# A change to a kernel

A Trainium2 kernel in raw Bass for eight cores. Each change is traced through the code before it is run; then its result is given, and at the end why.

## The inputs

From the reference program:

~~~python
kernel_name = 'mk_seq_postln_d1_jaxref_1024_720e92'
def setup_inputs(seed: int = 0):
    np.random.seed(seed)
    _w = jnp.asarray
    def _L0_attn_setup():
        import jax, jax.numpy as jnp
        import numpy as np
        EPS_LAM = 1e-08
        LN_EPS = 1e-05
        def _linear_recurrence(lam, values):
            B, T, D = values.shape
            a = jnp.broadcast_to(lam[None, None, :], (B, T, D))
            def combine(e1, e2):
                a1, b1 = e1
                a2, b2 = e2
                return (a1 * a2, a2 * b1 + b2)
            _, h = jax.lax.associative_scan(combine, (a, values), axis=1)
            return h
        key = jax.random.key(seed)
        ks = jax.random.split(key, 8)
        B, T, D = (8, 8192, 1024)
        x = jax.random.normal(ks[0], (B, T, D), dtype=jnp.float32)
        log_lambda_raw = jax.random.normal(ks[1], (D,), dtype=jnp.float32) * 0.5 - 1.0
        Wb = jax.random.normal(ks[2], (D, D), dtype=jnp.float32) / np.sqrt(D)
        bb = jnp.zeros((D,), dtype=jnp.float32)
        Wc = jax.random.normal(ks[3], (D, D), dtype=jnp.float32) / np.sqrt(D)
        bc = jnp.zeros((D,), dtype=jnp.float32)
        gamma = jnp.ones((D,), dtype=jnp.float32)
        beta = jnp.zeros((D,), dtype=jnp.float32)
        return {'x': x, 'log_lambda_raw': log_lambda_raw, 'Wb': Wb, 'bb': bb, 'Wc': Wc, 'bc': bc, 'gamma': gamma, 'beta': beta}
    _L0_attn_in = _L0_attn_setup()
    def _L0_ffn_setup():
        import jax, jax.numpy as jnp
        import numpy as np
        INT8_MAX = 127.0
        def _absmax_scale(x, axes):
            amax = jnp.max(jnp.abs(x), axis=axes, keepdims=True)
            return jnp.maximum(amax, 1e-12) / INT8_MAX
        key = jax.random.key(seed)
        k1, k2 = jax.random.split(key)
        lhs = jax.random.normal(k1, (4, 8192, 1024), dtype=jnp.float32)
        rhs = jax.random.normal(k2, (1024, 1024), dtype=jnp.float32)
        return {'lhs': lhs, 'rhs': rhs}
    _L0_ffn_in = _L0_ffn_setup()
    _d = {
        "L0_attn_x": _L0_attn_in["x"],
        "L0_attn_log_lambda_raw": _L0_attn_in["log_lambda_raw"],
        "L0_attn_Wb": _L0_attn_in["Wb"],
        "L0_attn_bb": _L0_attn_in["bb"],
        "L0_attn_Wc": _L0_attn_in["Wc"],
        "L0_attn_bc": _L0_attn_in["bc"],
        "L0_attn_gamma": _L0_attn_in["gamma"],
        "L0_attn_beta": _L0_attn_in["beta"],
        "L0_ffn_rhs": _L0_ffn_in["rhs"],
    }
    _x0 = _d["L0_attn_x"]
    _d["L0_attn_x"] = jax.random.normal(jax.random.fold_in(jax.random.key(seed), 1), (8, 8192, 1024), dtype=_x0.dtype)
    del _x0
    return _d
~~~

## The kernel

This version passes the check below.

~~~python
import contextlib
import numpy as np
import concourse.bass as bass
import concourse.mybir as mybir
from concourse.bass_utils import run_bass_kernel_spmd
F32 = mybir.dt.float32
BF16 = mybir.dt.bfloat16
AF = mybir.ActivationFunctionType
OP = mybir.AluOpType
AX = mybir.AxisListType
C23 = 12582912.0
C52 = 6755399441055744.0
LN_EPS = 1e-5
D = 1024
NDT = D // 128
CT = 256
def build_nc(T=8192):
    NT = T // 128
    NCH = T // CT
    NH = 2 * NCH
    nc = bass.Bass("TRN2", target_bir_lowering=False)
    xd = nc.dram_tensor("x", [T, D], F32, kind="ExternalInput")
    xTd = nc.dram_tensor("xT", [NH, 128, 4 * CT], F32, kind="ExternalInput")
    wbTd = nc.dram_tensor("wbT", [4, 128, NDT * 256], F32, kind="ExternalInput")
    wcTd = nc.dram_tensor("wcT", [D, D], F32, kind="ExternalInput")
    rhsTd = nc.dram_tensor("rhsT", [D, D], F32, kind="ExternalInput")
    lrd = nc.dram_tensor("lraw", [128, NDT], F32, kind="ExternalInput")
    bbd = nc.dram_tensor("bb", [128, NDT], F32, kind="ExternalInput")
    bcd = nc.dram_tensor("bc", [D], F32, kind="ExternalInput")
    gad = nc.dram_tensor("gamma", [D], F32, kind="ExternalInput")
    bed = nc.dram_tensor("beta", [D], F32, kind="ExternalInput")
    yd = nc.dram_tensor("y", [T, D], F32, kind="ExternalOutput")
    with contextlib.ExitStack() as stk:
        E = stk.enter_context
        def sbt(name, shape, dt=F32):
            return E(nc.sbuf_tensor(name, shape, dt))
        def sems(names):
            return [E(nc.semaphore(n)) for n in names.split()]
        wbh = sbt("wbh", [128, NDT * D], BF16)
        wbl = sbt("wbl", [128, NDT * D], BF16)
        wch = sbt("wch", [128, NDT * D], BF16)
        wcl = sbt("wcl", [128, NDT * D], BF16)
        qrs = sbt("qrs", [128, NDT * D], BF16)
        gam = sbt("gam", [128, D])
        bet = sbt("bet", [128, D])
        bcr = sbt("bcr", [128, D])
        csr = sbt("csr", [128, D])
        XT = [sbt(f"XT{i}", [128, 4 * CT]) for i in range(2)]
        xh = [sbt(f"xh{i}", [128, NDT * CT], BF16) for i in range(2)]
        xl = [sbt(f"xl{i}", [128, NDT * CT], BF16) for i in range(2)]
        gS = sbt("gS", [128, NDT * CT])
        hh = [sbt(f"hh{i}", [128, NDT * CT], BF16) for i in range(2)]
        hl = [sbt(f"hl{i}", [128, NDT * CT], BF16) for i in range(2)]
        pool = sbt("pool", [128, 11 * D])
        qb = [sbt(f"qb{i}", [128, D], BF16) for i in range(2)]
        qT = [sbt(f"qT{i}", [128, D], BF16) for i in range(2)]
        junk = sbt("junk", [128, D], BF16)
        idf = sbt("idf", [128, 128])
        idb = sbt("idb", [128, 128], BF16)
        small = sbt("small", [128, 64])
        stats = [sbt(f"stats{p}", [128, 32]) for p in range(4)]
        def pl(i, n=1):
            return pool[:, i * D:(i + n) * D]
        X = [pl(0), pl(1), pl(6), pl(7)]
        Z = [pl(2), pl(3), pl(8), pl(9)]
        Tb, Aq, Ab = pl(4), pl(5), pl(10)
        ST = [pl(2, 2), pl(4, 2), pl(6, 2), pl(8, 2)]
        RS = [pl(j) for j in (10, 4, 5, 6, 7, 8, 9, 10)]
        def col(o, w=1):
            return small[:, o:o + w]
        lamc, omc, bbc, nbb, csc, ics = (col(8 * j, 8) for j in range(6))
        wS, wN, cxc, i127, eps = (col(48 + j) for j in range(5))
        SCI = {nm: j for j, nm in enumerate(
            ("szn0", "szn1", "mu1", "be1", "sq1", "va1", "rs1", "sr1", "mu2", "be2", "sq2", "va2", "rs2",
             "nm2", "am", "sro", "ivs", "sr2", "mu3", "be3", "sq3", "va3", "rs3", "nm3"))}
        def sc(i, nm):
            o = SCI[nm]
            return stats[i % 4][:, o:o + 1]
        ps1 = [E(nc.psum_tensor(f"psa{i}", [128, 512], F32)) for i in range(3)]
        ps2 = [E(nc.psum_tensor(f"psb{i}", [128, 512], F32)) for i in range(2)]
        ps3 = [E(nc.psum_tensor(f"psc{i}", [128, 512], F32)) for i in range(2)]
        psq = E(nc.psum_tensor("psq", [128, D], BF16))
        ld_lam, ld_bb, ld_g, ld_be, ld_bc = sems("ld_lam ld_bb ld_g ld_be ld_bc")
        ld_wb = sems("ld_wb0 ld_wb1 ld_wb2 ld_wb3 ld_wb4")
        ld_wc = sems("ld_wc0 ld_wc1 ld_wc2 ld_wc3")
        ld_r = sems("ld_r0 ld_r1 ld_r2 ld_r3 ld_r4 ld_r5 ld_r6 ld_r7")
        ld_xT = sems("ld_xT0 ld_xT1")
        ld_x = sems("ld_x0 ld_x1 ld_x2 ld_x3")
        st_y = sems("st_y0 st_y1 st_y2 st_y3")
        g_iota, v_id, v_set, a_lam, v_om, a_wh, v_wl, a_ch, v_cl = sems(
            "g_iota v_id v_set a_lam v_om a_wh v_wl a_ch v_cl")
        v_bb, p_bc, v_bc = sems("v_bb p_bc v_bc")
        v_mx, v_cs, a_rA, g_rc, v_rr, p_rt, a_rt, p_cs, v_csr = sems("v_mx v_cs a_rA g_rc v_rr p_rt a_rt p_cs v_csr")
        a_xh, g_xl, p_m1, v_scan, a_hh, g_hl = sems("a_xh g_xl p_m1 v_scan a_hh g_hl")
        g_xc, g_xb, p_m2, v_z, v_s1, v_t, a_s1, v_r1 = sems("g_xc g_xb p_m2 v_z v_s1 v_t a_s1 v_r1")
        v_s2, a_s2, a_nm2, a_n2, v_am, a_A, v_q, p_tq, a_qT = sems("v_s2 a_s2 a_nm2 a_n2 v_am a_A v_q p_tq a_qT")
        p_m3, v_t3, v_r2, v_s3, a_s3, a_nm3, a_y = sems("p_m3 v_t3 v_r2 v_s3 a_s3 a_nm3 a_y")
        def quarter(w, n, k0=0, k1=NDT):
            return w[:].rearrange("p (k f) -> p k f", k=NDT)[:, k0:k1, n * 256:(n + 1) * 256]
        def stq(n, k0=0, k1=NDT):
            return ST[n].rearrange("p (k f) -> p k f", k=NDT)[:, k0:k1, :]
        def wrow(w, k):
            return w[:, k * D:(k + 1) * D]
        def strow(k):
            return ST[k // 2][:, (k % 2) * D:(k % 2 + 1) * D]
        with nc.Block() as blk:
            @blk.sync
            def _(e):
                def load_xT(m):
                    if m >= 2:
                        e.wait_ge(a_xh, m - 1)
                        e.wait_ge(g_xl, m - 1)
                    e.dma_start(XT[m % 2][:], xTd.ap()[m]).then_inc(ld_xT[m % 2], 16)
                def load_x(i):
                    if i >= 4:
                        e.wait_ge(v_r1, i - 3)
                    e.dma_start(X[i % 4], bass.AP(xd, i * 128 * D, [[D, 128], [1, D]])).then_inc(ld_x[i % 4], 16)
                def load_wc(n):
                    e.wait_ge(v_wl, n + 1)
                    e.dma_start(ST[n].rearrange("p (k f) -> p k f", k=2),
                                bass.AP(wcTd, n * 256 * D, [[D, 128], [128 * D, 2], [1, D]])).then_inc(ld_wc[n], 16)
                def load_r(j):
                    if j == 7:
                        e.wait_ge(v_rr, 1)
                    elif j:
                        e.wait_ge(v_cl, (4, 4, 6, 6, 8, 8)[j - 1])
                    e.dma_start(RS[j], bass.AP(rhsTd, j * 128 * D, [[D, 128], [1, D]])).then_inc(ld_r[j], 16)
                load_xT(0)
                e.dma_start(ST[0][:, 0:1024], wbTd.ap()[0, :, 0:1024]).then_inc(ld_wb[0], 16)
                e.dma_start(ST[0][:, 1024:2048], wbTd.ap()[0, :, 1024:2048]).then_inc(ld_wb[4], 16)
                load_xT(1)
                for n in range(1, 4):
                    e.dma_start(ST[n], wbTd.ap()[n]).then_inc(ld_wb[n], 16)
                load_xT(2)
                load_xT(3)
                for n in range(4):
                    load_wc(n)
                load_r(0)
                e.dma_start(bcr[:], bass.AP(bcd, 0, [[0, 128], [1, D]])).then_inc(ld_bc, 16)
                load_x(0)
                for j in range(1, 4):
                    load_r(j)
                e.dma_start(bet[:], bass.AP(bed, 0, [[0, 128], [1, D]])).then_inc(ld_be, 16)
                e.dma_start(gam[:], bass.AP(gad, 0, [[0, 128], [1, D]])).then_inc(ld_g, 16)
                load_x(1)
                load_xT(4)
                for j in range(4, 8):
                    load_r(j)
                load_xT(5)
                for i in range(2, 4):
                    e.wait_ge(v_rr, i + 2)
                    load_x(i)
                for s in range(NT + 3):
                    if s + 6 < NH:
                        load_xT(s + 6)
                    if 4 <= s + 2 < NT:
                        load_x(s + 2)
                    if 0 <= s - 2 < NT:
                        i = s - 2
                        e.wait_ge(a_y, i + 1)
                        e.dma_start(bass.AP(yd, i * 128 * D, [[D, 128], [1, D]]), Z[i % 4]).then_inc(st_y[i % 4], 16)
                for r in range(4):
                    e.wait_ge(st_y[r], 16 * (NT // 4))
            @blk.gpsimd
            def _(e):
                e.iota(idf[:], [[1, 128]], channel_multiplier=0,
                       allow_small_or_imprecise_dtypes=True).then_inc(g_iota, 1)
                e.iota(junk[:, 0:128], [[0, 128]], channel_multiplier=1,
                       allow_small_or_imprecise_dtypes=True).then_inc(g_iota, 1)
                def x_lo(m):
                    c, h = m // 2, m % 2
                    e.wait_ge(a_xh, m + 1)
                    if c >= 2:
                        e.wait_ge(p_m1, 4 * (c - 2) + 4)
                    e.tensor_tensor(xl[c & 1][:, h * 1024:(h + 1) * 1024], XT[m % 2][:],
                                    xh[c & 1][:, h * 1024:(h + 1) * 1024], OP.subtract).then_inc(g_xl, 1)
                def rhs_clip(j):
                    e.wait_ge(a_rA, j + 1)
                    e.tensor_scalar(RS[j], RS[j], cxc, 127.0, OP.subtract, OP.min).then_inc(g_rc, 1)
                def x_rows(i):
                    e.wait_ge(ld_x[i % 4], 16 * (i // 4 + 1))
                    if i < 2:
                        e.wait_ge(v_bc, 2)
                        e.wait_ge(v_cl, 2)
                    elif i < 4:
                        e.wait_ge(v_rr, i + 4)
                    if i >= 4:
                        e.wait_ge(st_y[i % 4], 16 * (i // 4))
                    e.tensor_tensor(Z[i % 4], X[i % 4], bcr[:], OP.add).then_inc(g_xc, 1)
                    e.wait_ge(g_xc, i + 1)
                    if i == 0:
                        e.wait_ge(ld_be, 16)
                    e.tensor_tensor(X[i % 4], X[i % 4], bet[:], OP.add).then_inc(g_xb, 1)
                def h_lo(m):
                    c, h = m // 2, m % 2
                    e.wait_ge(a_hh, m + 1)
                    if c >= 2:
                        e.wait_ge(p_m2, 4 * c - 4)
                    e.tensor_tensor(hl[c & 1][:, h * 1024:(h + 1) * 1024], gS[:, h * 1024:(h + 1) * 1024],
                                    hh[c & 1][:, h * 1024:(h + 1) * 1024], OP.subtract).then_inc(g_hl, 1)
                x_lo(0)
                x_lo(1)
                for s in range(-2, NT):
                    if s == 0:
                        rhs_clip(0)
                        rhs_clip(1)
                    if s == 1:
                        rhs_clip(4)
                    if s == 2:
                        rhs_clip(7)
                    if 0 <= s < NT:
                        x_rows(s)
                    if s == 0:
                        rhs_clip(2)
                    if s + 4 < NH:
                        x_lo(s + 4)
                    if s == 1:
                        rhs_clip(5)
                    if s + 2 < NH:
                        h_lo(s + 2)
                    if s == 0:
                        rhs_clip(3)
                    if s == 1:
                        rhs_clip(6)
            @blk.tensor
            def _(e):
                def mm1(c, g):
                    p, n = c & 1, 4 * c + g
                    b = n % 3
                    if g == 0:
                        e.wait_ge(a_xh, 2 * c + 1)
                    if n >= 3:
                        e.wait_ge(v_scan, 2 * (n - 3) + 2)
                    idx = 0
                    for t, (wt, xt) in enumerate(((wbh, xh), (wbl, xh), (wbh, xl))):
                        if t == 1 and c == 0:
                            e.wait_ge(v_wl, g + 1)
                        if t == 2 and g == 0:
                            e.wait_ge(g_xl, 2 * c + 2)
                        for kk in range(NDT):
                            if t == 0 and kk % 4 == 0 and c == 0:
                                e.wait_ge(a_wh, 1 + kk // 4 if g == 0 else g + 2)
                            if t == 0 and kk == 4 and g == 0:
                                e.wait_ge(a_xh, 2 * c + 2)
                            for jo in range(2):
                                j = 2 * g + jo
                                ins = e.matmul(ps1[b][:, jo * CT:(jo + 1) * CT],
                                               wt[:, kk * D + j * 128: kk * D + (j + 1) * 128],
                                               xt[p][:, kk * CT:(kk + 1) * CT],
                                               start=(idx == 0), stop=(idx == 47))
                                idx += 1
                    ins.then_inc(p_m1, 1)
                def bias_row():
                    e.wait_ge(v_bb, 2)
                    for h in range(2):
                        idx = 0
                        for t, (bt, wt) in enumerate(((qT[0], wch), (qT[1], wch), (qT[0], wcl))):
                            for kk in range(NDT):
                                if h == 0 and t == 0:
                                    e.wait_ge(a_ch, kk + 1)
                                if h == 0 and t == 2:
                                    e.wait_ge(v_cl, kk + 1)
                                ins = e.matmul(ps3[h][:], bt[:, kk * 128:(kk + 1) * 128],
                                               wt[:, kk * D + h * 512: kk * D + (h + 1) * 512],
                                               start=(idx == 0), stop=(idx == 23))
                                idx += 1
                        ins.then_inc(p_bc, 1)
                def rhs_T(j):
                    e.wait_ge(v_rr, j + 1)
                    if j:
                        e.wait_ge(a_rt, j)
                    else:
                        e.wait_ge(v_id, 2)
                    for kk in range(NDT):
                        ins = e.transpose(psq[:, kk * 128:(kk + 1) * 128],
                                          qT[j % 2][:, kk * 128:(kk + 1) * 128], idb[:])
                    ins.then_inc(p_rt, 1)
                def scale_row():
                    e.wait_ge(v_cs, 16)
                    e.wait_ge(v_bc, 2)
                    for j in range(NDT):
                        ins = e.transpose(ps3[j // 4][:, (j % 4) * 128:(j % 4 + 1) * 128],
                                          csc[:, j:j + 1].broadcast_to([128, 128]), idf[:])
                    ins.then_inc(p_cs, 1)
                def mm2(i, h):
                    c = i // 2
                    p, to = c & 1, (i % 2) * 128
                    if i:
                        e.wait_ge(v_z, 2 * (i - 1) + h + 1)
                    if h == 0:
                        e.wait_ge(a_hh, 2 * c + 2)
                    idx = 0
                    for t, (ht, wt) in enumerate(((hh, wch), (hh, wcl), (hl, wch))):
                        if t == 2 and h == 0:
                            e.wait_ge(g_hl, 2 * c + 2)
                        for kk in range(NDT):
                            ins = e.matmul(ps2[h][:], ht[p][:, kk * CT + to: kk * CT + to + 128],
                                           wt[:, kk * D + h * 512: kk * D + (h + 1) * 512],
                                           start=(idx == 0), stop=(idx == 23))
                            idx += 1
                    ins.then_inc(p_m2, 1)
                def tq(i):
                    if i == 0:
                        e.wait_ge(a_rt, 8)
                    else:
                        e.wait_ge(a_qT, i)
                    e.wait_ge(v_q, i + 1)
                    for kk in range(NDT):
                        ins = e.transpose(psq[:, kk * 128:(kk + 1) * 128],
                                          qb[i % 2][:, kk * 128:(kk + 1) * 128], idb[:])
                    ins.then_inc(p_tq, 1)
                def mm3(i, h):
                    if i == 0:
                        e.wait_ge(v_csr, h + 1)
                    else:
                        e.wait_ge(v_t3, 2 * (i - 1) + h + 1)
                    e.wait_ge(a_qT, i + 1)
                    for kk in range(NDT):
                        ins = e.matmul(ps3[h][:], qT[i % 2][:, kk * 128:(kk + 1) * 128],
                                       qrs[:, kk * D + h * 512: kk * D + (h + 1) * 512],
                                       start=(kk == 0), stop=(kk == NDT - 1))
                    ins.then_inc(p_m3, 1)
                for s in range(-2, NT - 2):
                    if s > 2:
                        tq(s - 2)
                    c, h = (s + 2) // 2, s % 2
                    mm1(c, 2 * h)
                    if s == 1:
                        rhs_T(2)
                    if s == 2:
                        rhs_T(6)
                    mm1(c, 2 * h + 1)
                    if s == 1:
                        rhs_T(3)
                    if s == 2:
                        rhs_T(7)
                        scale_row()
                        tq(0)
                    if 0 <= s - 2:
                        mm3(s - 2, 0)
                        mm3(s - 2, 1)
                    if s == 0:
                        bias_row()
                    if 0 <= s:
                        mm2(s, 0)
                        if s < 2:
                            rhs_T(4 * s)
                        mm2(s, 1)
                        if s < 2:
                            rhs_T(4 * s + 1)
                for i in range(NT - 2, NT):
                    mm2(i, 0)
                    mm2(i, 1)
                for i in range(NT - 4, NT):
                    tq(i)
                    mm3(i, 0)
                    mm3(i, 1)
            @blk.vector
            def _(e):
                def w_lo(n):
                    e.wait_ge(a_wh, n + 2)
                    e.tensor_tensor(quarter(wbl, n), stq(n), quarter(wbh, n), OP.subtract).then_inc(v_wl, 1)
                def wc_lo(k):
                    e.wait_ge(a_ch, k + 1)
                    e.scalar_tensor_tensor(wrow(wcl, k), strow(k), omc[:, k:k + 1], wrow(wch, k),
                                           OP.mult, OP.subtract).then_inc(v_cl, 1)
                def rhs_max(j):
                    e.wait_ge(ld_r[j], 16)
                    e.tensor_reduce(csc[:, j:j + 1], RS[j], AX.X, OP.max,
                                    apply_absolute_value=True).then_inc(v_mx, 1)
                    e.wait_ge(v_mx, j + 1)
                    e.tensor_scalar(csc[:, j:j + 1], csc[:, j:j + 1], 1e-12, i127, OP.max, OP.mult).then_inc(v_cs, 1)
                    e.wait_ge(v_cs, 2 * j + 1)
                    e.reciprocal(ics[:, j:j + 1], csc[:, j:j + 1]).then_inc(v_cs, 1)
                def rhs_round(j):
                    e.wait_ge(g_rc, j + 1)
                    if j < 2:
                        e.wait_ge(p_bc, 2)
                    else:
                        e.wait_ge(p_rt, j - 1)
                    e.tensor_scalar(qT[j % 2][:], RS[j], -127.0, None, OP.max).then_inc(v_rr, 1)
                def scan(n):
                    c, g = n // 4, n % 4
                    e.wait_ge(p_m1, n + 1)
                    if c:
                        e.wait_ge(a_hh, 2 * (c - 1) + g // 2 + 1)
                        e.wait_ge(g_hl, 2 * (c - 1) + g // 2 + 1)
                        e.wait_ge(v_scan, 2 * (n - 4) + 2)
                    for jo in range(2):
                        j = 2 * g + jo
                        init = gS[:, j * CT + CT - 1: j * CT + CT] if c else nbb[:, j:j + 1]
                        e.tensor_tensor_scan(gS[:, j * CT:(j + 1) * CT],
                                             lamc[:, j:j + 1].broadcast_to([128, CT]),
                                             ps1[n % 3][:, jo * CT:(jo + 1) * CT],
                                             init, OP.mult, OP.add).then_inc(v_scan, 1)
                def z_evac(i, h):
                    e.wait_ge(p_m2, 2 * i + h + 1)
                    e.wait_ge(g_xc, i + 1)
                    zh = Z[i % 4][:, h * 512:(h + 1) * 512]
                    e.scalar_tensor_tensor(zh, ps2[h][:], 1.0, zh, OP.mult, OP.add,
                                           accum_out=sc(i, f"szn{h}")).then_inc(v_z, 1)
                def mean_bias(mu, be, vsem, n):
                    e.wait_ge(vsem, n)
                    e.scalar_tensor_tensor(be, mu, mu, eps, OP.mult, OP.subtract, reverse1=True).then_inc(vsem, 1)
                def norm1_t(i):
                    if i == 0:
                        e.wait_ge(v_rr, 2)
                    e.wait_ge(v_z, 2 * i + 2)
                    e.tensor_scalar(sc(i, "mu1"), sc(i, "szn0"), sc(i, "szn1"), -1.0 / D,
                                    OP.add, OP.mult).then_inc(v_s1, 1)
                    mean_bias(sc(i, "mu1"), sc(i, "be1"), v_s1, 2 * i + 1)
                    if i == 0:
                        e.wait_ge(ld_g, 16)
                    e.scalar_tensor_tensor(Tb, Z[i % 4], sc(i, "mu1"), gam[:], OP.add, OP.mult).then_inc(v_t, 1)
                def norm1_r(i):
                    e.wait_ge(v_t, i + 1)
                    e.wait_ge(a_s1, 3 * i + 3)
                    e.wait_ge(g_xb, i + 1)
                    e.scalar_tensor_tensor(Z[i % 4], Tb, sc(i, "rs1"), X[i % 4], OP.mult, OP.add,
                                           accum_out=sc(i, "sr1")).then_inc(v_r1, 1)
                    e.wait_ge(v_r1, i + 1)
                    e.tensor_scalar(sc(i, "mu2"), sc(i, "sr1"), -1.0 / D, None, OP.mult).then_inc(v_s2, 1)
                    mean_bias(sc(i, "mu2"), sc(i, "be2"), v_s2, 2 * i + 1)
                def absmax(i):
                    e.wait_ge(a_n2, i + 1)
                    e.tensor_reduce(sc(i, "am"), Z[i % 4], AX.X, OP.max, apply_absolute_value=True).then_inc(v_am, 1)
                    e.wait_ge(v_am, 3 * i + 1)
                    e.tensor_scalar(sc(i, "sro"), sc(i, "am"), 1e-12, i127, OP.max, OP.mult).then_inc(v_am, 1)
                    e.wait_ge(v_am, 3 * i + 2)
                    e.reciprocal(sc(i, "ivs"), sc(i, "sro")).then_inc(v_am, 1)
                def q_round(i):
                    e.wait_ge(a_A, i + 1)
                    if i >= 2:
                        e.wait_ge(p_tq, i - 1)
                    e.tensor_scalar(qb[i % 2][:], Aq, cxc, None, OP.subtract).then_inc(v_q, 1)
                def mm3_evac(i):
                    for h in range(2):
                        e.wait_ge(p_m3, 2 * i + h + 1)
                        if h == 0:
                            e.wait_ge(v_am, 3 * i + 2)
                            e.wait_ge(v_csr, 2)
                            e.wait_ge(v_rr, 8)
                        e.scalar_tensor_tensor(Ab[:, h * 512:(h + 1) * 512], ps3[h][:], sc(i, "sro"),
                                               csr[:, h * 512:(h + 1) * 512], OP.mult, OP.mult).then_inc(v_t3, 1)
                    e.wait_ge(v_t3, 2 * i + 2)
                    e.wait_ge(a_A, i + 1)
                    e.scalar_tensor_tensor(Z[i % 4], Ab, 1.0, Z[i % 4], OP.mult, OP.add,
                                           accum_out=sc(i, "sr2")).then_inc(v_r2, 1)
                    e.wait_ge(v_r2, i + 1)
                    e.tensor_scalar(sc(i, "mu3"), sc(i, "sr2"), -1.0 / D, None, OP.mult).then_inc(v_s3, 1)
                    mean_bias(sc(i, "mu3"), sc(i, "be3"), v_s3, 2 * i + 1)
                e.memset(wS, 1.0).then_inc(v_set, 1)
                e.memset(i127, 127.0).then_inc(v_set, 1)
                e.memset(eps, LN_EPS).then_inc(v_set, 1)
                e.wait_ge(v_set, 3)
                e.reciprocal(i127, i127).then_inc(v_set, 1)
                e.tensor_scalar(wS, wS, C52, C52, OP.add, OP.subtract).then_inc(v_set, 1)
                e.wait_ge(v_set, 5)
                e.tensor_scalar(wN, wS, -1.0, 1.0, OP.mult, OP.add).then_inc(v_set, 1)
                e.tensor_scalar(cxc, wS, C52, C23, OP.mult, OP.bypass).then_inc(v_set, 1)
                e.wait_ge(v_set, 7)
                e.scalar_tensor_tensor(cxc, wN, C23, cxc, OP.mult, OP.add).then_inc(v_set, 1)
                e.wait_ge(g_iota, 2)
                e.tensor_tensor(idf[:], idf[:], junk[:, 0:128], OP.is_equal).then_inc(v_id, 1)
                e.wait_ge(v_id, 1)
                e.tensor_copy(idb[:], idf[:]).then_inc(v_id, 1)
                w_lo(0)
                e.wait_ge(a_lam, 1)
                e.tensor_scalar(omc, lamc, -1.0, 1.0, OP.mult, OP.add).then_inc(v_om, 1)
                w_lo(1)
                e.wait_ge(v_om, 1)
                e.tensor_scalar(ics, omc, 1e-30, None, OP.max).then_inc(v_om, 1)
                e.wait_ge(v_om, 2)
                e.reciprocal(ics, ics).then_inc(v_om, 1)
                e.wait_ge(v_om, 3)
                e.wait_ge(ld_bb, 16)
                e.tensor_tensor(bbc, bbc, ics, OP.mult).then_inc(v_om, 1)
                e.wait_ge(v_om, 4)
                e.tensor_scalar(nbb, bbc, -1.0, None, OP.mult).then_inc(v_om, 1)
                w_lo(2)
                e.wait_ge(v_om, 5)
                bbb = bbc.unsqueeze(2).broadcast_to([128, NDT, 128])
                e.tensor_copy(qT[0][:].rearrange("p (k f) -> p k f", k=NDT), bbb).then_inc(v_bb, 1)
                e.wait_ge(v_bb, 1)
                e.tensor_tensor(qT[1][:].rearrange("p (k f) -> p k f", k=NDT), bbb,
                                qT[0][:].rearrange("p (k f) -> p k f", k=NDT), OP.subtract).then_inc(v_bb, 1)
                scan(0)
                w_lo(3)
                for k in range(2):
                    scan(1 + k)
                    wc_lo(k)
                scan(3)
                for k in range(2, NDT):
                    wc_lo(k)
                for s in range(0, NT - 1):
                    i = s - 1
                    if s:
                        z_evac(i, 1)
                        norm1_t(i)
                        if s == 1:
                            rhs_round(2)
                        if s == 2:
                            rhs_round(6)
                        norm1_r(i)
                    if s + 2 < NT:
                        scan(2 * (s + 2))
                    if s == 0:
                        rhs_max(0)
                        rhs_max(1)
                    if s == 1:
                        rhs_max(5)
                    if s == 2:
                        rhs_round(7)
                    if s:
                        absmax(i)
                    if s == 1:
                        rhs_round(3)
                        rhs_max(6)
                    if s + 2 < NT:
                        scan(2 * (s + 2) + 1)
                    if s == 0:
                        rhs_max(2)
                        for h in range(2):
                            e.wait_ge(p_bc, h + 1)
                            if h == 0:
                                e.wait_ge(ld_bc, 16)
                            e.tensor_tensor(bcr[:, h * 512:(h + 1) * 512], ps3[h][:],
                                            bcr[:, h * 512:(h + 1) * 512], OP.add).then_inc(v_bc, 1)
                        rhs_round(0)
                        rhs_max(3)
                        rhs_round(1)
                        rhs_max(4)
                    if s == 2:
                        e.wait_ge(p_cs, 1)
                        for h in range(2):
                            e.tensor_copy(csr[:, h * 512:(h + 1) * 512], ps3[h][:]).then_inc(v_csr, 1)
                    if s:
                        q_round(i)
                    if s == 1:
                        rhs_round(4)
                        rhs_max(7)
                        rhs_round(5)
                    if 0 <= s - 2 < NT - 4:
                        mm3_evac(s - 2)
                    z_evac(s, 0)
                z_evac(NT - 2, 1)
                norm1_t(NT - 2)
                norm1_r(NT - 2)
                z_evac(NT - 1, 0)
                absmax(NT - 2)
                z_evac(NT - 1, 1)
                norm1_t(NT - 1)
                q_round(NT - 2)
                norm1_r(NT - 1)
                mm3_evac(NT - 4)
                absmax(NT - 1)
                q_round(NT - 1)
                mm3_evac(NT - 3)
                mm3_evac(NT - 2)
                mm3_evac(NT - 1)
            @blk.scalar
            def _(e):
                def x_hi(m):
                    c, h = m // 2, m % 2
                    e.wait_ge(ld_xT[m % 2], 16 * (m // 2 + 1))
                    if c >= 2:
                        e.wait_ge(p_m1, 4 * (c - 2) + 4)
                    e.copy(xh[c & 1][:, h * 1024:(h + 1) * 1024], XT[m % 2][:]).then_inc(a_xh, 1)
                def w_hi(n):
                    if n == 0:
                        for k0 in (0, 4):
                            e.wait_ge(ld_wb[k0], 16)
                            e.copy(quarter(wbh, 0, k0, k0 + 4), stq(0, k0, k0 + 4)).then_inc(a_wh, 1)
                    else:
                        e.wait_ge(ld_wb[n], 16)
                        e.copy(quarter(wbh, n), stq(n)).then_inc(a_wh, 1)
                def wc_hi(k):
                    e.wait_ge(ld_wc[k // 2], 16)
                    if k == 0:
                        e.wait_ge(v_om, 1)
                    e.activation(wrow(wch, k), strow(k), AF.Copy, scale=omc[:, k:k + 1]).then_inc(a_ch, 1)
                def rhs_A(j):
                    e.wait_ge(v_cs, 2 * j + 2)
                    e.activation(RS[j], RS[j], AF.Identity, bias=cxc, scale=ics[:, j:j + 1]).then_inc(a_rA, 1)
                def rhs_evac(j):
                    e.wait_ge(p_rt, j + 1)
                    e.copy(qrs[:].rearrange("p (k f) -> p k f", k=NDT)[:, :, j * 128:(j + 1) * 128],
                           psq[:].rearrange("p (k f) -> p k f", k=NDT)).then_inc(a_rt, 1)
                def h_hi(m):
                    c, h = m // 2, m % 2
                    e.wait_ge(v_scan, 4 * m + 4)
                    if c >= 2:
                        e.wait_ge(p_m2, 4 * c - 4)
                    e.copy(hh[c & 1][:, h * 1024:(h + 1) * 1024], gS[:, h * 1024:(h + 1) * 1024]).then_inc(a_hh, 1)
                def q_T(i):
                    e.wait_ge(p_tq, i + 1)
                    if i >= 2:
                        e.wait_ge(p_m3, 2 * (i - 2) + 2)
                    else:
                        e.wait_ge(p_rt, 7 + i)
                    e.copy(qT[i % 2][:], psq[:]).then_inc(a_qT, 1)
                def rstd(i, t, vsem, asem):
                    sq, be, va, rs = (sc(i, x + t) for x in ("sq", "be", "va", "rs"))
                    e.wait_ge(asem, 3 * i + 1)
                    e.wait_ge(vsem, 2 * i + 2)
                    e.activation(va, sq, AF.Ln, bias=be, scale=1.0 / D).then_inc(asem, 1)
                    e.wait_ge(asem, 3 * i + 2)
                    e.activation(rs, va, AF.Exp, bias=0.0, scale=-0.5).then_inc(asem, 1)
                def norm1(i):
                    e.wait_ge(v_z, 2 * i + 2)
                    e.activation(junk[:], Z[i % 4], AF.Square, accum_out=sc(i, "sq1")).then_inc(a_s1, 1)
                    rstd(i, "1", v_s1, a_s1)
                def norm2(i):
                    e.wait_ge(v_r1, i + 1)
                    e.activation(junk[:], Z[i % 4], AF.Square, accum_out=sc(i, "sq2")).then_inc(a_s2, 1)
                    rstd(i, "2", v_s2, a_s2)
                    e.wait_ge(a_s2, 3 * i + 3)
                    e.activation(sc(i, "nm2"), sc(i, "mu2"), AF.Copy, scale=sc(i, "rs2")).then_inc(a_nm2, 1)
                    e.wait_ge(a_nm2, i + 1)
                    e.activation(Z[i % 4], Z[i % 4], AF.Identity, bias=sc(i, "nm2"),
                                 scale=sc(i, "rs2")).then_inc(a_n2, 1)
                def scale_q(i):
                    e.wait_ge(a_n2, i + 1)
                    e.wait_ge(v_am, 3 * i + 3)
                    if i:
                        e.wait_ge(v_q, i)
                    else:
                        e.wait_ge(v_rr, 3)
                    e.activation(Aq, Z[i % 4], AF.Identity, bias=cxc, scale=sc(i, "ivs")).then_inc(a_A, 1)
                def norm3(i):
                    e.wait_ge(v_r2, i + 1)
                    e.activation(junk[:], Z[i % 4], AF.Square, accum_out=sc(i, "sq3")).then_inc(a_s3, 1)
                    rstd(i, "3", v_s3, a_s3)
                    e.wait_ge(a_s3, 3 * i + 3)
                    e.activation(sc(i, "nm3"), sc(i, "mu3"), AF.Copy, scale=sc(i, "rs3")).then_inc(a_nm3, 1)
                    e.wait_ge(a_nm3, i + 1)
                    e.activation(Z[i % 4], Z[i % 4], AF.Identity, bias=sc(i, "nm3"),
                                 scale=sc(i, "rs3")).then_inc(a_y, 1)
                e.dma_start(lamc, lrd.ap()).then_inc(ld_lam, 16)
                e.dma_start(bbc, bbd.ap()).then_inc(ld_bb, 16)
                e.wait_ge(ld_lam, 16)
                e.activation(lamc, lamc, AF.Sigmoid).then_inc(a_lam, 1)
                x_hi(0)
                w_hi(0)
                x_hi(1)
                w_hi(1)
                w_hi(2)
                x_hi(2)
                w_hi(3)
                x_hi(3)
                h_hi(0)
                for k in range(NDT):
                    wc_hi(k)
                    if k == 3:
                        h_hi(1)
                rhs_A(0)
                rhs_A(1)
                rhs_A(2)
                for s in range(0, NT - 1):
                    if s == 2:
                        rhs_evac(5)
                    if 2 < s < NT - 2:
                        q_T(s - 2)
                    i = s - 1
                    if s:
                        norm1(i)
                    if s == 1:
                        rhs_evac(2)
                    if s + 4 < NH:
                        x_hi(s + 4)
                    if s == 0:
                        rhs_A(3)
                        rhs_evac(0)
                        rhs_A(4)
                    if s == 1:
                        rhs_A(5)
                    if s == 2:
                        rhs_evac(6)
                    if s:
                        norm2(i)
                    if s == 1:
                        rhs_evac(3)
                    if s == 2:
                        rhs_evac(7)
                        q_T(0)
                    if s:
                        scale_q(i)
                    if s == 1:
                        rhs_A(6)
                    if s + 2 < NH:
                        h_hi(s + 2)
                    if s == 0:
                        rhs_evac(1)
                    if s == 1:
                        rhs_evac(4)
                        rhs_A(7)
                    if 0 <= s - 2 < NT - 4:
                        norm3(s - 2)
                norm1(NT - 2)
                norm2(NT - 2)
                q_T(NT - 4)
                scale_q(NT - 2)
                norm1(NT - 1)
                q_T(NT - 3)
                norm2(NT - 1)
                q_T(NT - 2)
                scale_q(NT - 1)
                norm3(NT - 4)
                q_T(NT - 1)
                norm3(NT - 3)
                norm3(NT - 2)
                norm3(NT - 1)
    return nc
def kernel(L0_attn_x, L0_attn_log_lambda_raw, L0_attn_Wb, L0_attn_bb,
           L0_attn_Wc, L0_attn_bc, L0_attn_gamma, L0_attn_beta, L0_ffn_rhs):
    B, T, _ = L0_attn_x.shape
    nc = build_nc(T=T)
    nc.finalize()
    def quarters(w):
        return np.ascontiguousarray(np.asarray(w).T.reshape(NDT, 128, 4, 256).transpose(2, 1, 0, 3)).reshape(4, 128, -1)
    def halves(x):
        x = x.reshape(T // CT, CT, 2, 4, 128).transpose(0, 2, 4, 3, 1)
        return np.ascontiguousarray(x).reshape(T // CT * 2, 128, 4 * CT)
    base = {
        "wbT": quarters(L0_attn_Wb),
        "wcT": np.ascontiguousarray(np.asarray(L0_attn_Wc).T),
        "rhsT": np.ascontiguousarray(np.asarray(L0_ffn_rhs).T),
        "lraw": np.ascontiguousarray(np.asarray(L0_attn_log_lambda_raw).reshape(NDT, 128).T),
        "bb": np.ascontiguousarray(np.asarray(L0_attn_bb).reshape(NDT, 128).T),
        "bc": np.ascontiguousarray(np.asarray(L0_attn_bc)),
        "gamma": np.ascontiguousarray(np.asarray(L0_attn_gamma)),
        "beta": np.ascontiguousarray(np.asarray(L0_attn_beta)),
    }
    x = np.asarray(L0_attn_x)
    in_maps = [dict(base, x=np.ascontiguousarray(x[b]), xT=halves(x[b]))
               for b in range(B)]
    res = run_bass_kernel_spmd(nc, in_maps, core_ids=list(range(B)))
    return np.stack([np.asarray(res.results[b]["y"]) for b in range(B)], axis=0)
~~~

## The check

Each version is built for the chip and then run in the instruction-level simulator with its race detector on. The run must end, and the outputs must be finite and agree with the reference within bounds. A version can fail by a data race, a semaphore race, a deadlock, NaN or inf, wrong values, a read of memory that it has not written, or a refusal by the build. The simulator fills memory that was never written with NaN and refuses most reads of bytes that still belong to an earlier tile. The race detector takes semaphore waits and drains, with what follows from them, as order. Queue order serves between TensorE's matmuls and transposes, except in the row-tile case below; on another engine it does not order a compute instruction's write after an earlier compute instruction's read, whatever the distance. It also counts as data races, when nothing orders them, two engines on one PSUM bank and 32-partition quadrant, reads included; two matmuls from different row tiles of one tiling mode into one bank and quadrant; and two Pool instructions in which different Q7 cores both read or both write the same 16 partitions, the cores being counted from each operand's start partition. A wait on an engine's compute instruction covers its earlier compute instructions. Most reads of SBUF or PSUM bytes last written under another tensor's name are refused, padding included.

## Change 1, to the kernel above

~~~diff
--- before.py
+++ after.py
@@ -93,7 +93,8 @@
         v_mx, v_cs, a_rA, g_rc, v_rr, p_rt, a_rt, p_cs, v_csr = sems("v_mx v_cs a_rA g_rc v_rr p_rt a_rt p_cs v_csr")
         a_xh, g_xl, p_m1, v_scan, a_hh, g_hl = sems("a_xh g_xl p_m1 v_scan a_hh g_hl")
         g_xc, g_xb, p_m2, v_z, v_s1, v_t, a_s1, v_r1 = sems("g_xc g_xb p_m2 v_z v_s1 v_t a_s1 v_r1")
-        v_s2, a_s2, a_nm2, a_n2, v_am, a_A, v_q, p_tq, a_qT = sems("v_s2 a_s2 a_nm2 a_n2 v_am a_A v_q p_tq a_qT")
+        v_s2, a_s2, a_nm2, a_n2, v_am, a_A, v_q = sems("v_s2 a_s2 a_nm2 a_n2 v_am a_A v_q")
+        ld_qT = sems("ld_qT0 ld_qT1")
         p_m3, v_t3, v_r2, v_s3, a_s3, a_nm3, a_y = sems("p_m3 v_t3 v_r2 v_s3 a_s3 a_nm3 a_y")
         def quarter(w, n, k0=0, k1=NDT):
             return w[:].rearrange("p (k f) -> p k f", k=NDT)[:, k0:k1, n * 256:(n + 1) * 256]
@@ -125,6 +126,14 @@
                     elif j:
                         e.wait_ge(v_cl, (4, 4, 6, 6, 8, 8)[j - 1])
                     e.dma_start(RS[j], bass.AP(rhsTd, j * 128 * D, [[D, 128], [1, D]])).then_inc(ld_r[j], 16)
+                def turn_q(i):
+                    if i >= 2:
+                        e.wait_ge(p_m3, 2 * (i - 2) + 2)
+                    else:
+                        e.wait_ge(p_rt, 7 + i)
+                    e.wait_ge(v_q, i + 1)
+                    e.dma_start_transpose(qT[i % 2][:].rearrange("p (k f) -> p k f", k=NDT),
+                                          qb[i % 2][:]).then_inc(ld_qT[i % 2], 16)
                 load_xT(0)
                 e.dma_start(ST[0][:, 0:1024], wbTd.ap()[0, :, 0:1024]).then_inc(ld_wb[0], 16)
                 e.dma_start(ST[0][:, 1024:2048], wbTd.ap()[0, :, 1024:2048]).then_inc(ld_wb[4], 16)
@@ -155,6 +164,12 @@
                         load_xT(s + 6)
                     if 4 <= s + 2 < NT:
                         load_x(s + 2)
+                    if 0 < s < NT - 2:
+                        turn_q(s - 1)
+                    if s == NT - 2:
+                        turn_q(NT - 3)
+                        turn_q(NT - 2)
+                        turn_q(NT - 1)
                     if 0 <= s - 2 < NT:
                         i = s - 2
                         e.wait_ge(a_y, i + 1)
@@ -299,30 +314,18 @@
                                            start=(idx == 0), stop=(idx == 23))
                             idx += 1
                     ins.then_inc(p_m2, 1)
-                def tq(i):
-                    if i == 0:
-                        e.wait_ge(a_rt, 8)
-                    else:
-                        e.wait_ge(a_qT, i)
-                    e.wait_ge(v_q, i + 1)
-                    for kk in range(NDT):
-                        ins = e.transpose(psq[:, kk * 128:(kk + 1) * 128],
-                                          qb[i % 2][:, kk * 128:(kk + 1) * 128], idb[:])
-                    ins.then_inc(p_tq, 1)
                 def mm3(i, h):
                     if i == 0:
                         e.wait_ge(v_csr, h + 1)
                     else:
                         e.wait_ge(v_t3, 2 * (i - 1) + h + 1)
-                    e.wait_ge(a_qT, i + 1)
+                    e.wait_ge(ld_qT[i % 2], 16 * (i // 2 + 1))
                     for kk in range(NDT):
                         ins = e.matmul(ps3[h][:], qT[i % 2][:, kk * 128:(kk + 1) * 128],
                                        qrs[:, kk * D + h * 512: kk * D + (h + 1) * 512],
                                        start=(kk == 0), stop=(kk == NDT - 1))
                     ins.then_inc(p_m3, 1)
                 for s in range(-2, NT - 2):
-                    if s > 2:
-                        tq(s - 2)
                     c, h = (s + 2) // 2, s % 2
                     mm1(c, 2 * h)
                     if s == 1:
@@ -335,7 +338,6 @@
                     if s == 2:
                         rhs_T(7)
                         scale_row()
-                        tq(0)
                     if 0 <= s - 2:
                         mm3(s - 2, 0)
                         mm3(s - 2, 1)
@@ -352,7 +354,6 @@
                     mm2(i, 0)
                     mm2(i, 1)
                 for i in range(NT - 4, NT):
-                    tq(i)
                     mm3(i, 0)
                     mm3(i, 1)
             @blk.vector
@@ -431,7 +432,7 @@
                 def q_round(i):
                     e.wait_ge(a_A, i + 1)
                     if i >= 2:
-                        e.wait_ge(p_tq, i - 1)
+                        e.wait_ge(ld_qT[i % 2], 16 * (i // 2))
                     e.tensor_scalar(qb[i % 2][:], Aq, cxc, None, OP.subtract).then_inc(v_q, 1)
                 def mm3_evac(i):
                     for h in range(2):
@@ -592,13 +593,6 @@
                     if c >= 2:
                         e.wait_ge(p_m2, 4 * c - 4)
                     e.copy(hh[c & 1][:, h * 1024:(h + 1) * 1024], gS[:, h * 1024:(h + 1) * 1024]).then_inc(a_hh, 1)
-                def q_T(i):
-                    e.wait_ge(p_tq, i + 1)
-                    if i >= 2:
-                        e.wait_ge(p_m3, 2 * (i - 2) + 2)
-                    else:
-                        e.wait_ge(p_rt, 7 + i)
-                    e.copy(qT[i % 2][:], psq[:]).then_inc(a_qT, 1)
                 def rstd(i, t, vsem, asem):
                     sq, be, va, rs = (sc(i, x + t) for x in ("sq", "be", "va", "rs"))
                     e.wait_ge(asem, 3 * i + 1)
@@ -659,8 +653,6 @@
                 for s in range(0, NT - 1):
                     if s == 2:
                         rhs_evac(5)
-                    if 2 < s < NT - 2:
-                        q_T(s - 2)
                     i = s - 1
                     if s:
                         norm1(i)
@@ -682,7 +674,6 @@
                         rhs_evac(3)
                     if s == 2:
                         rhs_evac(7)
-                        q_T(0)
                     if s:
                         scale_q(i)
                     if s == 1:
@@ -698,15 +689,11 @@
                         norm3(s - 2)
                 norm1(NT - 2)
                 norm2(NT - 2)
-                q_T(NT - 4)
                 scale_q(NT - 2)
                 norm1(NT - 1)
-                q_T(NT - 3)
                 norm2(NT - 1)
-                q_T(NT - 2)
                 scale_q(NT - 1)
                 norm3(NT - 4)
-                q_T(NT - 1)
                 norm3(NT - 3)
                 norm3(NT - 2)
                 norm3(NT - 1)
~~~

### Trace

1. Hunks in order.
- Semaphores: `p_tq` and `a_qT` go, `ld_qT0` and `ld_qT1` come.
- SP: new `turn_q(i)`, a DMA transpose from `qb[i % 2]` into `qT[i % 2]`, adding 16 to `ld_qT[i % 2]`.
- SP loop: `turn_q(s - 1)` for 0 < s < NT-2, and three calls at s = NT-2.
- PE: `tq` goes with its waits (`a_rt >= 8`, `a_qT >= i`, `v_q >= i+1`). `mm3` waits on `ld_qT` instead of `a_qT`. The calls of `tq` go.
- DVE: `q_round` waits on `ld_qT[i % 2] >= 16 * (i // 2)` instead of `p_tq`.
- ACT: `q_T` goes with its waits (`p_tq`, `p_m3`, `p_rt`) and all its calls.

2. Names. `p_tq` was read in `q_round` and `q_T`, and `a_qT` in `tq` and `mm3`. Every such line is deleted or rewritten, so no dead name is left. The two new semaphores replace two old ones.

3. Is the new DMA legal? The Trainium skill's DMA page wants HWDGE, an SBUF destination, a 2-byte dtype, a partition count that is a multiple of 16, and 32-byte alignment. The queue is SP, `qT` and `qb` are bf16 in SBUF with 128 partitions, and rows are 2048 bytes. The view `"p (k f) -> p k f"` has shape [128, 8, 128] and steps partitions in dim 0 only. If block k receives the transpose of `qb[:, k*128:(k+1)*128]`, `mm3` gets the same operand as before. The builder's handling of a 3-D output is not in the printed lines, so some doubt remains. All transposes are issued from SP, hence one stream; the corruption warning about two streams does not apply.

4. `qb` order. `turn_q(i)` waits `v_q >= i+1`, after `q_round(i)` wrote `qb[i % 2]`. The overwrite, `q_round(2)`, waits `ld_qT[0] >= 16`, which only the complete `turn_q(0)` gives. `q_round(3)` waits `ld_qT[1] >= 16`. For i = 10 the value is 80, the five transfers 0, 2, 4, 6 and 8. That closes `qb`.

5. `qT` order. `turn_q(0)` waits `p_rt >= 7`: `rhs_T(6)`, the last user of `qT[0]`, has finished, and it had waited for `rhs_round(6)`. `turn_q(1)` waits `p_rt >= 8` likewise for `qT[1]`. `turn_q(2)` waits `p_m3 >= 2`, so `mm3(0, 0)` and `mm3(0, 1)` have read `qT[0]`. The reader `mm3(i, h)` waits `16 * (i // 2 + 1)`, the full count. Closed.

6. Can different increments meet one `ld_qT` wait? `turn_q(2)` is issued only after `p_m3 >= 2`, and `mm3(0, ·)` has by then waited for 16. `q_round(2)` also passed its 16 before `v_q` reached 3, which `turn_q(2)` needs. So two transfers of one parity are never in flight together.

7. Can SP block the rest? At s = 1, `turn_q(0)` needs `p_rt >= 7`, given by PE at its s = 2. Before that PE needs `mm1(2, 0)` (xT 4 and 5, loaded in the prologue) and `rhs_round(6)` (all rhs loads are in the prologue). ACT's `x_hi(6)` at s = 2 needs `load_xT(6)`, issued at SP's s = 0. At s = 2, `turn_q(1)` needs `v_q >= 2`; DVE's `q_round(1)` needs `a_A >= 2` and, earlier on DVE, `p_cs`, none of which waits for SP's later work. Then y(0) needs `a_y >= 1`, from `mm3(0)` and `norm3(0)`. Pool's `x_rows(4)` waits `st_y[0]`, issued there.
Middle trip s = 10: `turn_q(9)` wants `p_m3 >= 16` and `v_q >= 10`, DVE's trip 10, with `z_evac(9, 1)` needing x(9), loaded at s = 7. Tail: `turn_q(NT-1)` wants `p_m3 >= 2*(NT-3)+2`; `mm3(NT-3)` wants `v_t3` from `mm3_evac(NT-4)`, which DVE runs before `q_round(NT-1)`. The y(NT-4) store behind it frees no tile needed earlier. No cycle appears.

8. The removed waits. `tq(0)` held `e.wait_ge(a_rt, 8)`, and `a_qT >= 1` came after `rhs_evac(7)` on ACT. Both ordered the writing of `qrs` before `mm3`. Does anything still do so? `rhs_evac(j)` writes columns `j*128:(j+1)*128` of each of the eight blocks. `mm3(0, 0)` reads columns 0 to 511, j = 0 to 3; `mm3(0, 1)` reads 512 to 1023, j = 4 to 7.
On PE, `rhs_T(7)` waits `a_rt >= 7`, so evacuations 0 to 6 are covered. `rhs_evac(7)` cannot begin until `p_rt >= 8`, the end of that same `rhs_T(7)`.

9. Does any wait between `rhs_T(7)` and `mm3(0, 1)` imply `a_rt >= 8`?
- `scale_row`: `v_cs >= 16` (DVE s = 1) and `v_bc >= 2` (s = 0). No.
- `ld_qT[0] >= 16`: `turn_q(0)` follows `p_rt >= 7` and `v_q >= 1`. `q_round(0)` follows `scale_q(0)` on ACT at s = 1, before `rhs_evac(4)`. SP's earlier waits reach `a_xh >= 6`, `x_hi(5)` at s = 1. No.
- `v_csr >= 2`: DVE at s = 2, after `absmax(1)`, which waits `a_n2 >= 2`. ACT's order at s = 2 is `rhs_evac(5)`, `norm1(1)`, `x_hi(6)`, `rhs_evac(6)`, `norm2(1)`, `rhs_evac(7)`, `scale_q(1)`. `a_n2` comes from `norm2(1)`, one place too early. DVE's first wait beyond it is `a_A >= 2` in `q_round(1)`, which stands after the `csr` copies.
- `scan(8)` and `scan(9)` want `a_hh >= 3`, set at ACT's s = 0; `rhs_round(7)` wants `g_rc >= 8` and `p_rt >= 6`. No.
So ACT's write of `qrs` columns 896 to 1023 and PE's read in `mm3(0, 1)` have nothing between them. Engines run independently without a semaphore; the likely timing favours the write, but timing is not order.

10. Later tiles. `mm3(1, 0)` waits `v_t3 >= 1`, after `q_round(1)` on DVE, hence after `scale_q(1)` and `rhs_evac(7)`. Only the first tile is exposed. `psq` is now used by `rhs_T` and `rhs_evac` alone, and `rhs_T(j)` waits `a_rt >= j`, so it is safe.

11. Weighing. The missing order on `qrs` between `rhs_evac(7)` and `mm3(0, 1)` exists on every schedule, and the race detector goes by semaphores. Deadlock and semaphore races close; a builder refusal of the transpose form remains a lesser possibility. The forecast is a data race.

Verdict before the run: it fails with a data race (chance of passing: 6 in 100).

### Result

The version failed with a data race.

~~~text
RaceCondition: Single-core race (core 0)
READ(qrs) without proper synchronization with prior op WRITE(qrs) which is Activation instruction #60, but this READ is only synchronized with Activation instructions through #59.
Prior Instruction I-16283 : ACT TensorCopy out=[dt.bfloat16@qrs_set+896:[[8192, 128], [1024, 8], [1, 128]]] in=[dt.bfloat16@psq_set:[[1024, 128], [1, 1024]]]  update:S[a_rt]++1
Current Instruction I-2213 :  PE Matmult out=[dt.float32@psc1_set:[[512, 128], [1, 512]]] in=[dt.bfloat16@qrs_set+512:[[8192, 128], [1, 512]], dt.bfloat16@qT0_set:[[1024, 128], [1, 128]]] start_tensor_calc=True stop_tensor_calc=False tile_size=(128, 128) tile_position=(0, 0) 
~~~

## Trying a fix

Steps 8 and 9 found this fault. Activation #60, writing `qrs_set+896` with `a_rt`++1, is `rhs_evac(7)`; the PE read of `qrs_set+512` into `psc1` is `mm3(0, 1)`, ordered only through #59. A repair must supply `a_rt >= 8` before that read; `mm3` at i == 0 is the reader itself.

~~~diff
--- before.py
+++ after.py
@@ -318,4 +318,5 @@
                     if i == 0:
                         e.wait_ge(v_csr, h + 1)
+                        e.wait_ge(a_rt, 8)
                     else:
                         e.wait_ge(v_t3, 2 * (i - 1) + h + 1)
~~~

The eighth count of `a_rt` completes `rhs_evac(7)`, so all of `qrs` is written before the first `mm3`; later ones follow in PE's queue. `rhs_evac(7)` needs `rhs_T(7)`, already issued, and `norm2(1)`, whose matmuls lie in PE's earlier trips, so no cycle arises. The total of `a_rt` is exactly 8. The remaining risk is the block order that the DMA transpose gives its 3-D output, which the race may have hidden. Chance of passing: 85 in 100.

The patched version passed the check.

The run confirms that the added `e.wait_ge(a_rt, 8)` cures the race and that the transpose's block order and the absence of a cycle hold in the simulator; the patched version was not run on a chip. The transposes stay on SP. The wait also holds `mm3(0, 0)`, which reads columns that evacuations 0 to 3 write, so its overlap with `rhs_evac(7)` is given up, as in the passing kernel. A wait at `h == 1` alone is untested.

## Why change 1 failed

The rule is the check's: semaphore waits and drains, with what follows from them, give order across engines. In the passing kernel two chains protected the read: `tq(0)` waited for the eighth `a_rt`, and `q_T(0)`, which gave `a_qT`, stood after the last evacuation on ACT. The change removed both. The Trainium skill's architecture overview calls unsynchronised access by two engines a real hazard, so a chip could read an unfinished slice of `qrs`. The failing version was not run on a chip.

The trace in hindsight. Step 9 decided it: it followed the waits before `mm3(0, 1)` and found `a_n2` "one place too early", which agrees with the message's #59 against #60. Step 8 had named the lost `a_rt` wait and the right columns. The builder doubt in step 3 is settled, since the failing version was built and ran as far as the race and the patched version passed. The patched version keeps the transposes, so the block layout that step 3 assumed and the absence of a cycle in step 7 hold in the simulator. The runs showed no second fault.

To carry over. When a stage that moved data between engines is replaced by a DMA, list each wait that goes with it and ask which other buffers it ordered for the consumer; here the wait that guarded `psq` also guarded `qrs`.
